# A change to a kernel

A Trainium2 kernel in raw Bass. Each change is traced through the code before it is run; then its result is given, and at the end why.

## The inputs

From the reference program:

~~~python
kernel_name = 'mk_dlrm_tower_d1_rec_r8_a5f555'
~~~

The reference program's inputs, by name, type and shape:

~~~text
dense_ctx: float32 [2048, 16]
ids: int32 [2048, 32]
tbl_0: float32 [1000, 64]
tbl_1: float32 [125000, 64]
tbl_2: float32 [1250, 64]
tbl_3: float32 [12500, 64]
tbl_4: float32 [12500, 64]
tbl_5: float32 [1250, 64]
tbl_6: float32 [1000, 64]
tbl_7: float32 [1000, 64]
tbl_8: float32 [12500, 64]
tbl_9: float32 [12500, 64]
tbl_10: float32 [125000, 64]
tbl_11: float32 [12500, 64]
tbl_12: float32 [125000, 64]
tbl_13: float32 [12500, 64]
tbl_14: float32 [1250, 64]
tbl_15: float32 [1000, 64]
tbl_16: float32 [1250, 64]
tbl_17: float32 [1250, 64]
tbl_18: float32 [12500, 64]
tbl_19: float32 [1000, 64]
tbl_20: float32 [12500, 64]
tbl_21: float32 [1000, 64]
tbl_22: float32 [1000, 64]
tbl_23: float32 [1000, 64]
tbl_24: float32 [1000, 64]
tbl_25: float32 [1000, 64]
tbl_26: float32 [1250, 64]
tbl_27: float32 [1250, 64]
tbl_28: float32 [1000, 64]
tbl_29: float32 [1000, 64]
tbl_30: float32 [1000, 64]
tbl_31: float32 [1000, 64]
W_top1: float32 [544, 512]
b_top1: float32 [512]
W_top2: float32 [512, 256]
b_top2: float32 [256]
W_top3: float32 [256, 1]
L0_rec_kernels: float32 [496, 64, 64]
~~~

## The kernel

This version passes the check below.

~~~python
import concourse.bass as bass
from concourse import mybir
from contextlib import ExitStack
P = 128
BATCH, FIELDS, DIM = 2048, 32, 64
DENSE = 16
N1, N2 = 512, 256
COUPLES = FIELDS // 2
TILE = 512
WIDTHS = [128, 384, 512, 512, 512]
TILES = len(WIDTHS)
GATHER_SLOTS = 8
XT_SLOTS = 20
FIRST_EXTRA = XT_SLOTS
EXTRAS = 4
Y_SLOTS = 3
GROUP_SLOTS = [4] * TILES
PROD_SLOTS = 8
SPLIT_WIDTH = 256
SETS = COUPLES // 4
QUADRANTS = 4
STRIPS = 32
J1, J2 = N1 // P, N2 // P
K_CHUNKS = [2, 4, 8, 8, 8, 8, 8, 8, 8, 8, 8, 8, 8, 8, 8, 8, 6]
def steps_of_tile():
    steps = []
    for k in range(COUPLES):
        if k == COUPLES - 1:
            steps += [("inner", SETS - 1, n) for n in range(3)]
        steps += [("pair", k, m) for m in range(k - k % 2)]
        if k % 4 == 0 and k:
            steps += [("inner", k // 4 - 1, n) for n in range(3)]
    return steps
def inner_units(s, n):
    a, b, c, d, e, f, g, h = range(8 * s, 8 * s + 8)
    return [((a, (c, d)), (h, (e, f))),
            ((c, (b, d)), (f, (e, g))),
            ((g, (e, h)), (b, (a, d)))][n]
def units_of(step):
    kind, k, m = step
    if kind == "pair":
        return (2 * k, (2 * m, 2 * m + 1)), (2 * k + 1, (2 * m, 2 * m + 1))
    return inner_units(k, m)
STEPS = steps_of_tile()
N_STEPS = len(STEPS)
UNITS = 2 * N_STEPS
CHUNK_STEPS = 2 * STRIPS
CHUNKS = -(-N_STEPS // CHUNK_STEPS)
PAIRS = FIELDS * (FIELDS - 1) // 2
assert sum(WIDTHS) == BATCH and 4 * UNITS // 2 >= PAIRS and sum(K_CHUNKS) == N_STEPS
def step_at(*step):
    return STEPS.index(step)
def k_chunk(d):
    c = 0
    while d >= sum(K_CHUNKS[:c + 1]):
        c += 1
    return c
def pack(t):
    return TILE // WIDTHS[t]
def step_columns(t):
    return 32 if WIDTHS[t] >= SPLIT_WIDTH else P
def groups(t):
    size = GROUP_SLOTS[t] * pack(t)
    return list(range(0, N_STEPS, size)) + [N_STEPS]
def group_number(t, d):
    return sum(len(groups(before)) - 1 for before in range(t)) + d // (GROUP_SLOTS[t] * pack(t))
def ends_chunk(t, g):
    end = groups(t)[g + 1]
    return end == N_STEPS or end % CHUNK_STEPS == 0
assert all(P % pack(t) == 0 and N_STEPS % pack(t) == 0 and CHUNK_STEPS % (GROUP_SLOTS[t] * pack(t)) == 0
           for t in range(TILES))
def unit_place(u):
    r = u % (QUADRANTS * STRIPS)
    return r % QUADRANTS, r // QUADRANTS
def last_step_of_couple(k):
    out = 0
    for d, (kind, a, b) in enumerate(STEPS):
        if kind == "pair" and k in (a, b) or kind == "inner" and a == k // 4:
            out = d
    return out
def first_step_of_couple(k):
    return min(d for d, (kind, a, _) in enumerate(STEPS) if kind == "pair" and a >= k)
def rowsets(t):
    return WIDTHS[t] // P
def first_block(t):
    return sum(WIDTHS[:t]) // P
def visits_ahead(t):
    return {1: [(0, 112), (2, 116)], 2: [(0, 100), (2, 112)]}.get(t, [(0, 84), (2, 100), (4, 116)])
def visits(t):
    early = {1: [(4, 4), (6, 14), (8, 26), (10, 44)], 2: [(4, 2), (6, 12), (8, 24), (10, 40)]}
    return early.get(t, [(6, 8), (8, 20), (10, 36)]) + [(12, 56), (14, 72)]
def mlp_steps(t):
    return (4, 4, 8, 12) if t == 1 else (4, 12, 20, 28)
def first_tile_work():
    work = {d: [] for d in range(N_STEPS)}
    p = pack(0)
    for k in range(COUPLES):
        d = first_step_of_couple(k)
        d = d if k <= 8 else d - 3 if k < COUPLES - 1 else step_at("inner", SETS - 1, 0) - 9
        work[d // p * p].append(("couple", 0, k))
    for s, d in enumerate((first_step_of_couple(4), step_at("inner", 1, 0) - 6, step_at("inner", 2, 0) - 8,
                           step_at("inner", SETS - 1, 0) - 7)):
        work[d // p * p].append(("extra", 0, s))
    for k, d in visits_ahead(1):
        work[d].append(("couples", 1, k))
    work[108].append(("fields", 0, 0))
    return work
def later_tile_work(t):
    work = {d: [] for d in range(N_STEPS)}
    p = pack(t)
    for d, what in zip(mlp_steps(t), (("mlp1", t - 1, 0), ("mlp1", t - 1, 1), ("mlp2", t - 1, 0), ("mlp3", t - 1, 0))):
        work[d].append(what)
    for k, d in visits(t):
        work[d // p * p].append(("couples", t, k))
    work[76].append(("fields", t, 0))
    if t + 1 < TILES:
        for k, d in visits_ahead(t + 1):
            work[d // p * p].append(("couples", t + 1, k))
    work[0].append(("extra", t, 0))
    for s in range(1, SETS):
        work[(step_at("inner", s - 1, 2) + 10) // p * p].append(("extra", t, s))
    return work
def plan(t):
    work = first_tile_work() if t == 0 else later_tile_work(t)
    order = []
    for d in range(N_STEPS):
        order += work[d]
        order.append(("step", t, d))
        if d + 1 in groups(t):
            g = groups(t).index(d + 1) - 1
            if g > 0:
                order.append(("sum", t, g - 1))
            elif t > 0:
                order.append(("sum", t - 1, len(groups(t - 1)) - 2))
    if t == TILES - 1:
        order.append(("sum", t, len(groups(t)) - 2))
        order += [("mlp1", t, 0), ("mlp1", t, 1), ("mlp2", t, 0), ("mlp3", t, 0)]
    return order
PLAN = [what for t in range(TILES) for what in plan(t)]
Y_ORDER = [what for what in PLAN if what[0] not in ("sum", "extra") and (what[0] != "step" or what[2] % pack(what[1]) == 0)]
Y_USES = {what: u for u, what in enumerate(Y_ORDER)}
def runs_of(t):
    runs, d = [], 0
    while d < N_STEPS:
        (kind, k, m), n = STEPS[d], 1
        if d % pack(t) < pack(t) - 1 and kind == "pair" and STEPS[d + 1] == ("pair", k, m + 1):
            n = 1 + (slot_of(t, m + 1) == slot_of(t, m) + 1)
        runs.append((d, n))
        d += n
    return runs
def y_use(kind, t, n):
    return Y_USES[(kind, t, n // pack(t) * pack(t) if kind == "step" else n)]
def copy_use(t, k):
    for what in [("couple", t, k)] + [("couples", t, k), ("couples", t, k - 1)]:
        if what in Y_USES:
            return Y_USES[what]
def act_uses_through(u):
    return sum(what[0] != "step" for what in Y_ORDER[:u + 1])
def copied(t, k):
    return act_uses_through(copy_use(t, k))
GATHER_LEAD = 56
STEPS_BEFORE = {}
_steps = 0
for _what in PLAN:
    STEPS_BEFORE[_what] = _steps
    _steps += _what[0] == "step"
FULL_STEPS = [0]
for _t in range(TILES):
    for _d in range(N_STEPS):
        FULL_STEPS.append(FULL_STEPS[-1] + WIDTHS[_t] / TILE)
def steps_before_gather(t, k, i):
    what = Y_ORDER[copy_use(t, k)]
    goal = FULL_STEPS[STEPS_BEFORE[what]] - GATHER_LEAD + i + 2 * rowsets(t) * (k - what[2])
    return sum(done <= goal for done in FULL_STEPS) - 1 if goal > 0 else 0
def slot_of(t, k):
    return (COUPLES * t + k) % XT_SLOTS
def slots_of(t, step):
    kind, k, m = step
    if kind == "pair":
        return slot_of(t, m), slot_of(t, m)
    return [(slot_of(t, 4 * k + 1), slot_of(t, 4 * k + 2)),
            (FIRST_EXTRA, FIRST_EXTRA + 2), (FIRST_EXTRA + 1, FIRST_EXTRA + 3)][m]
def tower_program(nc, dense, ids, tables, pair_k, w1, w1z, b1, w2, b2, w3, out):
    f32, i32 = mybir.dt.float32, mybir.dt.int32
    ACT = mybir.ActivationFunctionType
    ALU = mybir.AluOpType
    with ExitStack() as ctx:
        def sb(name, shape, dt=f32):
            return ctx.enter_context(nc.sbuf_tensor(name, shape, dt))
        def bank(name, shape):
            return ctx.enter_context(nc.psum_tensor(name, shape, f32))
        def sem(name):
            return ctx.enter_context(nc.semaphore(name))
        kw = sb("kw", [P, N_STEPS, P])
        xt = sb("xt", [P, XT_SLOTS + EXTRAS, TILE])
        prod = sb("prod", [P, PROD_SLOTS, 2 * TILE])
        rows = sb("rows", [P, GATHER_SLOTS, TILE // P, 2, DIM])
        h_in = sb("h_in", [P, CHUNKS, 2, TILE])
        z_rows = sb("z_rows", [P, TILE // P, 2, DIM])
        z_in = sb("z_in", [P, TILE])
        h1 = sb("h1", [P, J1, TILE])
        h2 = sb("h2", [P, J2, TILE])
        w1_sb = sb("w1_sb", [P, CHUNKS, 2, N1])
        w1z_sb = sb("w1z_sb", [P, N1])
        w2_sb = sb("w2_sb", [P, J1, N2])
        w3_sb = sb("w3_sb", [P, J2])
        b1_sb = sb("b1_sb", [P, J1])
        b2_sb = sb("b2_sb", [P, J2])
        ids_sb = sb("ids_sb", [P, BATCH // P, FIELDS], i32)
        ident = sb("ident", [P, P])
        ones_strip = sb("ones_strip", [P, 63])
        y_banks = [bank(f"y{i}", [P, 2, TILE]) for i in range(Y_SLOTS)]
        accs = bank("accs", [P, 2, TILE])
        first_ids_loaded = sem("first_ids_loaded")
        ids_loaded = sem("ids_loaded")
        ident_zeroed = sem("ident_zeroed")
        strip_zeroed = sem("strip_zeroed")
        consts_made = sem("consts_made")
        z_rows_zeroed = sem("z_rows_zeroed")
        k_loaded = [sem(f"k_loaded{c}") for c in range(len(K_CHUNKS))]
        gathered = [sem(f"gathered{s}") for s in range(GATHER_SLOTS)]
        extra_made = sem("extra_made")
        y_full = sem("y_full")
        y_read = sem("y_read")
        act_read = sem("act_read")
        half_read = sem("half_read")
        summed = sem("summed")
        acc_read = sem("acc_read")
        fields_summed = sem("fields_summed")
        fields_doubled = sem("fields_doubled")
        dense_loaded = sem("dense_loaded")
        small_loaded = sem("small_loaded")
        weights_loaded = sem("weights_loaded")
        out_stored = sem("out_stored")
        block = ctx.enter_context(nc.Block())
        def y_part(t, d, n=1):
            u, w, i = y_use("step", t, d), WIDTHS[t], d % pack(t)
            y = y_banks[u % Y_SLOTS][:, :, i * w:(i + n) * w]
            return y if n == 1 else y.rearrange("p h (s b) -> p s h b", s=n)
        def prod_part(t, d, n=1):
            w, i = WIDTHS[t], d % (GROUP_SLOTS[t] * pack(t))
            slot = PROD_SLOTS // 2 * (group_number(t, d) % 2) + i // pack(t)
            first = i % pack(t) * 2 * w
            part = prod[:, slot, first:first + 2 * n * w]
            return part.rearrange("p (h b) -> p h b", h=2) if n == 1 else part.rearrange("p (s h b) -> p s h b", s=n, h=2)
        def couple(t, k):
            return COUPLES * t + k
        def rows_in(n):
            return sum(16 * 2 * rowsets(m // COUPLES) for m in range(n % GATHER_SLOTS, n + 1, GATHER_SLOTS))
        @block.gpsimd
        def _(pool):
            pool.memset(ident[:], 0.0).then_inc(ident_zeroed, 1)
            pool.wait_ge(ident_zeroed, 1)
            pool.affine_select(out=ident[:], in_=ident[:], compare_op=ALU.not_equal, fill=1.0, base=0,
                               pattern=[[-1, P]], channel_multiplier=1).then_inc(consts_made, 1)
            pool.wait_ge(first_ids_loaded, 16)
            for t in range(TILES):
                if t == 1:
                    pool.wait_ge(ids_loaded, 16)
                for k in range(COUPLES):
                    n = couple(t, k)
                    s = n % GATHER_SLOTS
                    if n >= GATHER_SLOTS:
                        pool.wait_ge(y_full, copy_use(*divmod(n - GATHER_SLOTS, COUPLES)) + 1)
                        pool.wait_ge(fields_summed, n - GATHER_SLOTS + 1)
                    for h in range(2):
                        for c in range(rowsets(t)):
                            f = 2 * k + h
                            b = first_block(t) + c
                            steps = steps_before_gather(t, k, rowsets(t) * h + c) if t > 0 else 0
                            if steps > 0:
                                pool.wait_ge(y_read, steps)
                            pool.indirect_dma_start(
                                out=rows[:, s, c, h, :], out_offset=None, in_=tables[f],
                                in_offset=bass.IndirectOffsetOnAxis(ap=ids_sb[:, b, f:f + 1], axis=0)
                            ).then_inc(gathered[s], 16)
            for s in range(GATHER_SLOTS):
                pool.wait_ge(gathered[s], rows_in(COUPLES * TILES - GATHER_SLOTS + s))
        @block.sync
        def _(sp):
            sp.dma_start(ids_sb[:, 0:rowsets(0), :], ids[:, 0:rowsets(0), :]).then_inc(first_ids_loaded, 16)
            sp.dma_start(ids_sb[:, rowsets(0):, :], ids[:, rowsets(0):, :]).then_inc(ids_loaded, 16)
            first = 0
            for c, n in enumerate(K_CHUNKS):
                sp.dma_start(kw[:, first:first + n, :],
                             pair_k[:, first * P:(first + n) * P].rearrange("p (k e) -> p k e", e=P)
                             ).then_inc(k_loaded[c], 16)
                first += n
            sp.dma_start(b1_sb[:], b1).then_inc(small_loaded, 16)
            sp.dma_start(b2_sb[:], b2).then_inc(small_loaded, 16)
            sp.dma_start(w3_sb[:], w3).then_inc(small_loaded, 16)
            sp.dma_start(w1_sb[:], w1).then_inc(weights_loaded, 16)
            sp.dma_start(w1z_sb[:], w1z).then_inc(weights_loaded, 16)
            sp.dma_start(w2_sb[:], w2).then_inc(weights_loaded, 16)
            sp.wait_ge(z_rows_zeroed, 1)
            for t in range(TILES):
                if t > 0:
                    sp.wait_ge(y_full, y_use("fields", t - 1, 0) + 1)
                for half in range(2):
                    sp.dma_start(z_rows[:, 0:rowsets(t), half, FIELDS:FIELDS + DENSE],
                                 dense[:, first_block(t):first_block(t) + rowsets(t), :]).then_inc(dense_loaded, 16)
        @block.scalar
        def _(act):
            def copy_couples(t, k, count):
                u = copy_use(t, k)
                w = WIDTHS[t]
                act.wait_ge(y_full, u + 1)
                if couple(t, k) >= XT_SLOTS:
                    before, kb = divmod(couple(t, k) + count - 1 - XT_SLOTS, COUPLES)
                    act.wait_ge(y_read, N_STEPS * before + last_step_of_couple(kb) + 1)
                s = slot_of(t, k)
                nc.scalar.copy(xt[:, s:s + count, 0:w], y_banks[u % Y_SLOTS][:, 0:count, 0:w]).then_inc(act_read, 1)
            def make_extra(t, s):
                b, d, e = [slot_of(t, 4 * s + n) for n in range(3)]
                g = slot_of(t, 4 * s + 3)
                act.wait_ge(act_read, copied(t, 4 * s + 3))
                if s > 0:
                    act.wait_ge(y_read, N_STEPS * t + step_at("inner", s - 1, 2) + 1)
                elif t > 0:
                    act.wait_ge(y_read, N_STEPS * (t - 1) + step_at("inner", SETS - 1, 2) + 1)
                x0, x1, x2, x3 = range(FIRST_EXTRA, FIRST_EXTRA + EXTRAS)
                w = WIDTHS[t]
                nc.scalar.copy(xt[0:DIM, x0, 0:w], xt[DIM:P, b, 0:w]).then_inc(extra_made, 1)
                nc.scalar.copy(xt[0:DIM, x3, 0:w], xt[0:DIM, b, 0:w]).then_inc(extra_made, 1)
                nc.scalar.copy(xt[DIM:P, x0:x3 + 1:3, 0:w], xt[DIM:P, d:d + 1, 0:w].to_broadcast([DIM, 2, w])
                               ).then_inc(extra_made, 1)
                nc.scalar.copy(xt[0:DIM, x1:x2 + 1, 0:w], xt[0:DIM, e:e + 1, 0:w].to_broadcast([DIM, 2, w])
                               ).then_inc(extra_made, 1)
                nc.scalar.copy(xt[DIM:P, x2, 0:w], xt[0:DIM, g, 0:w]).then_inc(extra_made, 1)
                nc.scalar.copy(xt[DIM:P, x1, 0:w], xt[DIM:P, g, 0:w]).then_inc(extra_made, 1)
            def read_acc(t, c):
                act.wait_ge(summed, group_number(t, min(CHUNK_STEPS * (c + 1), N_STEPS) - 1) + 1)
                if t > 0:
                    act.wait_ge(y_full, y_use("mlp1", t - 1, 1) + 1)
                w = WIDTHS[t]
                nc.scalar.copy(h_in[:, c, :, 0:w], accs[:, :, 0:w]).then_inc(acc_read, 1)
            def read_fields(t):
                u = y_use("fields", t, 0)
                w = WIDTHS[t]
                act.wait_ge(y_full, u + 1)
                nc.scalar.copy(z_in[:, 0:w], y_banks[u % Y_SLOTS][:, 0, 0:w]).then_inc(act_read, 1)
            def read_mlp1(t, pair):
                u = y_use("mlp1", t, pair)
                w = WIDTHS[t]
                if t == 0 and pair == 0:
                    act.wait_ge(small_loaded, 48)
                elif pair == 0:
                    act.wait_ge(y_full, y_use("mlp2", t - 1, 0) + 1)
                    act.wait_ge(out_stored, 16 * t)
                act.wait_ge(y_full, u + 1)
                for h, done in enumerate((half_read, act_read)):
                    j = 2 * pair + h
                    nc.scalar.activation(h1[:, j, 0:w], y_banks[u % Y_SLOTS][:, h, 0:w], ACT.Relu,
                                         bias=b1_sb[:, j:j + 1]).then_inc(done, 1)
            def read_mlp2(t):
                u = y_use("mlp2", t, 0)
                w = WIDTHS[t]
                if t > 0:
                    act.wait_ge(y_full, y_use("mlp3", t - 1, 0) + 1)
                act.wait_ge(y_full, u + 1)
                for j, done in enumerate((half_read, act_read)):
                    nc.scalar.activation(h2[:, j, 0:w], y_banks[u % Y_SLOTS][:, j, 0:w], ACT.Relu,
                                         bias=b2_sb[:, j:j + 1]).then_inc(done, 1)
            def read_mlp3(t):
                u = y_use("mlp3", t, 0)
                w = WIDTHS[t]
                act.wait_ge(y_full, u + 1)
                nc.scalar.copy(h1[0:1, 0, 0:w], y_banks[u % Y_SLOTS][0:1, 0, 0:w]).then_inc(act_read, 1)
                act.wait_ge(act_read, act_uses_through(u))
                act.dma_start(out[0:1, P * first_block(t):P * first_block(t) + w], h1[0:1, 0, 0:w]
                              ).then_inc(out_stored, 16)
            for what, t, n in PLAN:
                if what == "couple":
                    copy_couples(t, n, 1)
                elif what == "couples":
                    copy_couples(t, n, 2)
                elif what == "extra":
                    make_extra(t, n)
                elif what == "sum" and ends_chunk(t, n):
                    read_acc(t, groups(t)[n] // CHUNK_STEPS)
                elif what == "fields":
                    read_fields(t)
                elif what == "mlp1":
                    read_mlp1(t, n)
                elif what == "mlp2":
                    read_mlp2(t)
                elif what == "mlp3":
                    read_mlp3(t)
            act.wait_ge(out_stored, 16 * TILES)
        @block.vector
        def _(dve):
            dve.memset(ones_strip[:], 0.0).then_inc(strip_zeroed, 1)
            dve.memset(z_rows[:], 0.0).then_inc(z_rows_zeroed, 1)
            dve.wait_ge(strip_zeroed, 1)
            dve.memset(ones_strip[:, STRIPS - 1:STRIPS], 1.0).then_inc(consts_made, 1)
            dve.wait_ge(z_rows_zeroed, 1)
            def field_sums(t, k):
                n = couple(t, k)
                dve.wait_ge(gathered[n % GATHER_SLOTS], rows_in(n))
                if k == 0 and t > 0:
                    dve.wait_ge(y_full, y_use("fields", t - 1, 0) + 1)
                nc.vector.reduce_sum(z_rows[:, 0:rowsets(t), 0, 2 * k:2 * k + 2],
                                     rows[:, n % GATHER_SLOTS, 0:rowsets(t), :, :], axis=mybir.AxisListType.X
                                     ).then_inc(fields_summed, 1)
                if k == COUPLES - 1:
                    dve.wait_ge(fields_summed, n + 1)
                    nc.vector.tensor_copy(z_rows[:, 0:rowsets(t), 1, 0:FIELDS], z_rows[:, 0:rowsets(t), 0, 0:FIELDS]
                                          ).then_inc(fields_doubled, 1)
            def multiply(t, d, n):
                g = group_number(t, d)
                w = WIDTHS[t]
                if d % pack(t) == 0:
                    dve.wait_ge(y_full, y_use("step", t, d) + 1)
                if g >= 2 and d in groups(t):
                    dve.wait_ge(summed, g - 1)
                if STEPS[d][0] == "inner" and STEPS[d][2] > 0:
                    dve.wait_ge(extra_made, 6 * (SETS * t + STEPS[d][1] + 1))
                m0, m1 = slots_of(t, STEPS[d])
                if n == 2:
                    x = xt[:, m0:m0 + 2, 0:w].rearrange("p s (h b) -> p s h b", h=1).to_broadcast([P, 2, 2, w])
                elif m0 == m1:
                    x = xt[:, m0:m0 + 1, 0:w].to_broadcast([P, 2, w])
                elif m0 < m1:
                    x = xt[:, m0:m1 + 1:m1 - m0, 0:w]
                nc.vector.tensor_tensor(prod_part(t, d, n), y_part(t, d, n), x, ALU.mult).then_inc(y_read, n)
            runs = [dict(runs_of(t)) for t in range(TILES)]
            for what, t, n in PLAN:
                if what == "couple":
                    field_sums(t, n)
                elif what == "couples":
                    for k in range(n, n + 2):
                        field_sums(t, k)
                elif what == "step" and n in runs[t]:
                    multiply(t, n, runs[t][n])
        @block.tensor
        def _(pe):
            def take_y(u):
                if u >= Y_SLOTS:
                    kind, t, d = Y_ORDER[u - Y_SLOTS]
                    if kind == "step":
                        pe.wait_ge(y_read, N_STEPS * t + d + pack(t))
                    else:
                        pe.wait_ge(act_read, act_uses_through(u - Y_SLOTS))
                return y_banks[u % Y_SLOTS]
            def transpose_couples(t, k, count):
                y = None
                for h in range(count):
                    n = couple(t, k + h)
                    s = n % GATHER_SLOTS
                    pe.wait_ge(gathered[s], rows_in(n))
                    if h == 0:
                        y = take_y(copy_use(t, k))
                    for c in range(rowsets(t)):
                        last = nc.tensor.transpose(y[:, h, P * c:P * c + P],
                                                   rows[:, s, c, :, :].rearrange("p h d -> p (h d)"), ident[:])
                last.then_inc(y_full, 1)
            def do_step(t, d):
                units = units_of(STEPS[d])
                pe.wait_ge(act_read, copied(t, max(units[0][0], units[1][0]) // 2))
                if t == 0 and (d == 0 or k_chunk(d) != k_chunk(d - 1)):
                    pe.wait_ge(k_loaded[k_chunk(d)], 16)
                if d % pack(t) == 0:
                    take_y(y_use("step", t, d))
                y = y_part(t, d)
                w = WIDTHS[t]
                size = step_columns(t)
                for first in range(0, P, size):
                    columns = slice(first, first + size)
                    for h in range(2):
                        part = slice(DIM * h, DIM * h + DIM)
                        last = nc.tensor.matmul(y[columns, h, :], kw[part, d, columns],
                                                xt[part, slot_of(t, units[h][0] // 2), 0:w], start=True, stop=True)
                if d % pack(t) == pack(t) - 1:
                    last.then_inc(y_full, 1)
            def sum_group(t, g):
                first, end = groups(t)[g:g + 2]
                c = CHUNKS * t + first // CHUNK_STEPS
                w = WIDTHS[t]
                if first % CHUNK_STEPS == 0 and c >= 1:
                    pe.wait_ge(acc_read, c)
                pe.wait_ge(y_read, N_STEPS * t + end)
                for u in range(2 * first, 2 * end):
                    q, s = unit_place(u)
                    for n in range(2):
                        part = slice(DIM * n, DIM * n + DIM)
                        last = nc.tensor.matmul(accs[32 * q:32 * q + 32, n, 0:w],
                                                ones_strip[part, STRIPS - 1 - s:2 * STRIPS - 1 - s],
                                                prod_part(t, u // 2)[part, u % 2, :], start=s == 0,
                                                stop=ends_chunk(t, g) and u >= 2 * end - QUADRANTS)
                last.then_inc(summed, 1)
            def transpose_fields(t):
                pe.wait_ge(fields_doubled, t + 1)
                pe.wait_ge(dense_loaded, 32 * (t + 1))
                y = take_y(y_use("fields", t, 0))
                for c in range(rowsets(t)):
                    last = nc.tensor.transpose(y[:, 0, P * c:P * c + P],
                                               z_rows[:, c, :, :].rearrange("p h d -> p (h d)"), ident[:])
                last.then_inc(y_full, 1)
            def mlp1(t, pair):
                if pair == 0:
                    if t == 0:
                        pe.wait_ge(weights_loaded, 48)
                    pe.wait_ge(act_read, act_uses_through(y_use("fields", t, 0)))
                    pe.wait_ge(acc_read, CHUNKS * (t + 1) - 1)
                w = WIDTHS[t]
                y = take_y(y_use("mlp1", t, pair))
                for h in range(2):
                    j = 2 * pair + h
                    for c in range(CHUNKS - 1):
                        for n in range(2):
                            nc.tensor.matmul(y[:, h, 0:w], w1_sb[:, c, n, j * P:(j + 1) * P], h_in[:, c, n, 0:w],
                                             start=c == 0 and n == 0, stop=False)
                for h in range(2):
                    part = slice(DIM * h, DIM * h + DIM)
                    j = 2 * pair + h
                    nc.tensor.matmul(y[:, h, 0:w], w1z_sb[part, j * P:(j + 1) * P], z_in[part, 0:w],
                                     start=False, stop=False)
                pe.wait_ge(acc_read, CHUNKS * (t + 1))
                for h in range(2):
                    j = 2 * pair + h
                    for n in range(2):
                        last = nc.tensor.matmul(y[:, h, 0:w], w1_sb[:, CHUNKS - 1, n, j * P:(j + 1) * P],
                                                h_in[:, CHUNKS - 1, n, 0:w], start=False, stop=n == 1)
                last.then_inc(y_full, 1)
            def mlp2(t):
                u = y_use("mlp2", t, 0)
                w = WIDTHS[t]
                for c in range(J1):
                    if c % 2 == 0:
                        pe.wait_ge(half_read, 3 * t + c // 2 + 1)
                    else:
                        pe.wait_ge(act_read, act_uses_through(y_use("mlp1", t, c // 2)))
                    if c == 0:
                        y = take_y(u)
                    for j in range(J2):
                        last = nc.tensor.matmul(y[:, j, 0:w], w2_sb[:, c, j * P:(j + 1) * P], h1[:, c, 0:w],
                                                start=c == 0, stop=c == J1 - 1)
                last.then_inc(y_full, 1)
            def mlp3(t):
                pe.wait_ge(half_read, 3 * t + 3)
                y = take_y(y_use("mlp3", t, 0))
                w = WIDTHS[t]
                for c in range(J2):
                    if c == J2 - 1:
                        pe.wait_ge(act_read, act_uses_through(y_use("mlp2", t, 0)))
                    last = nc.tensor.matmul(y[0:1, 0, 0:w], w3_sb[:, c:c + 1], h2[:, c, 0:w],
                                            start=c == 0, stop=c == J2 - 1)
                last.then_inc(y_full, 1)
            pe.wait_ge(consts_made, 2)
            for what, t, n in PLAN:
                if what == "couple":
                    transpose_couples(t, n, 1)
                elif what == "couples":
                    transpose_couples(t, n, 2)
                elif what == "step":
                    do_step(t, n)
                elif what == "sum":
                    sum_group(t, n)
                elif what == "fields":
                    transpose_fields(t)
                elif what == "mlp1":
                    mlp1(t, n)
                elif what == "mlp2":
                    mlp2(t)
                elif what == "mlp3":
                    mlp3(t)
def kernel(**inputs):
    import numpy as np
    import concourse.bacc as bacc
    from concourse.bass_utils import run_bass_kernel_spmd
    f32 = mybir.dt.float32
    nc = bacc.Bacc("TRN2", target_bir_lowering=False, num_devices=1)
    arrays = {}
    def dram_in(name, a):
        a = np.ascontiguousarray(a)
        arrays[name] = a
        return nc.dram_tensor(name, a.shape, mybir.dt.from_np(a.dtype), kind="ExternalInput").ap()
    ids = np.asarray(inputs["ids"]).reshape(BATCH // P, P, FIELDS).transpose(1, 0, 2)
    dense = np.asarray(inputs["dense_ctx"]).reshape(BATCH // P, P, DENSE).transpose(1, 0, 2)
    index = {}
    for i in range(FIELDS):
        for j in range(i + 1, FIELDS):
            index[(i, j)] = len(index)
    pair_k = np.asarray(inputs["L0_rec_kernels"])
    w_top1 = np.asarray(inputs["W_top1"])
    k = np.zeros((P, N_STEPS, P), pair_k.dtype)
    w1 = np.zeros((CHUNKS, 2, P, N1), w_top1.dtype)
    for d, step in enumerate(STEPS):
        for h, (i, targets) in enumerate(units_of(step)):
            u = 2 * d + h
            q, s = unit_place(u)
            for n, f in enumerate(targets):
                pair = index[(min(i, f), max(i, f))]
                k[DIM * h:DIM * h + DIM, d, DIM * n:DIM * n + DIM] = pair_k[pair] if i < f else pair_k[pair].T
                w1[u // (QUADRANTS * STRIPS), n, 32 * q + s] = w_top1[FIELDS + pair]
    w1z = np.zeros((P, N1), w_top1.dtype)
    for half in (0, DIM):
        w1z[half:half + FIELDS] = w_top1[:FIELDS]
        w1z[half + FIELDS:half + FIELDS + DENSE] = w_top1[FIELDS + PAIRS:]
    args = [
        dram_in("dense", dense),
        dram_in("ids", ids),
        [dram_in(f"tbl_{f}", np.asarray(inputs[f"tbl_{f}"])) for f in range(FIELDS)],
        dram_in("pair_k", k.reshape(P, N_STEPS * P)),
        dram_in("w1", w1.transpose(2, 0, 1, 3)),
        dram_in("w1z", w1z),
        dram_in("b1", np.asarray(inputs["b_top1"]).reshape(J1, P).T),
        dram_in("w2", np.asarray(inputs["W_top2"]).reshape(J1, P, N2).transpose(1, 0, 2)),
        dram_in("b2", np.asarray(inputs["b_top2"]).reshape(J2, P).T),
        dram_in("w3", np.asarray(inputs["W_top3"]).reshape(J2, P).T),
        nc.dram_tensor("out", (1, BATCH), f32, kind="ExternalOutput").ap(),
    ]
    tower_program(nc, *args)
    r = run_bass_kernel_spmd(nc, [arrays], core_ids=[0])
    return r.results[0]["out"].reshape(BATCH, 1)
~~~

## The check

Each version is built for the chip and then run in the instruction-level simulator with its race detector on. The run must end, and the outputs must be finite and agree with the reference within bounds. A version can fail by a data race, a semaphore race, a deadlock, NaN or inf, wrong values, a read of memory that it has not written, or a refusal by the build. The simulator fills memory that was never written with NaN and refuses most reads of bytes that still belong to an earlier tile.

## Change 1, to the kernel above

~~~diff
--- before.py
+++ after.py
@@ -9,8 +9,9 @@
 TILE = 512
 WIDTHS = [128, 384, 512, 512, 512]
 TILES = len(WIDTHS)
-GATHER_SLOTS = 8
-XT_SLOTS = 20
+GATHER_SLOTS = 7
+XT_SLOTS = 18
+HALF_SLOTS = 2
 FIRST_EXTRA = XT_SLOTS
 EXTRAS = 4
 Y_SLOTS = 3
@@ -84,11 +85,31 @@
     return WIDTHS[t] // P
 def first_block(t):
     return sum(WIDTHS[:t]) // P
-def visits_ahead(t):
-    return {1: [(0, 112), (2, 116)], 2: [(0, 100), (2, 112)]}.get(t, [(0, 84), (2, 100), (4, 116)])
-def visits(t):
-    early = {1: [(4, 4), (6, 14), (8, 26), (10, 44)], 2: [(4, 2), (6, 12), (8, 24), (10, 40)]}
-    return early.get(t, [(6, 8), (8, 20), (10, 36)]) + [(12, 56), (14, 72)]
+JOIN_MARGIN = 3
+JOIN_SPACING = 2.5
+JOIN_LEAD = 5
+FIRST_SPLITS = [(0, 100), (0, 104), (0, 110), (0, 116), (1, 1), (1, 4), (1, 9), (1, 14), (1, 20)]
+FIRST_JOINS = [(0, 108), (0, 112), (0, 120), (0, 123), (1, 4), (1, 8), (1, 13), (1, 18), (1, 24)]
+def full_steps(t, d):
+    return (N_STEPS * sum(WIDTHS[:t]) + d * WIDTHS[t]) / TILE
+def join_at(t, k):
+    if t == 1 and k < len(FIRST_JOINS):
+        return full_steps(*FIRST_JOINS[k])
+    d = first_step_of_couple(k) if k < COUPLES - 1 else step_at("inner", SETS - 1, 0) - 6
+    at = full_steps(t, d) - JOIN_MARGIN
+    return at if k == COUPLES - 1 else min(at, join_at(t, k + 1) - JOIN_SPACING)
+def split_at(t, k):
+    if t == 1 and k < len(FIRST_SPLITS):
+        return full_steps(*FIRST_SPLITS[k])
+    return join_at(t, k) - JOIN_LEAD
+def moves_of(t):
+    moves = {d: [] for d in range(N_STEPS)}
+    events = [(at(u, k), what, u, k) for u in range(1, TILES) for k in range(COUPLES)
+              for what, at in (("split", split_at), ("join", join_at))]
+    for at, what, u, k in sorted(events):
+        if full_steps(t, 0) <= at < full_steps(t, N_STEPS):
+            moves[int((at - full_steps(t, 0)) * TILE / WIDTHS[t] + 1e-6)].append((what, u, k))
+    return moves
 def mlp_steps(t):
     return (4, 4, 8, 12) if t == 1 else (4, 12, 20, 28)
 def first_tile_work():
@@ -101,30 +122,24 @@
     for s, d in enumerate((first_step_of_couple(4), step_at("inner", 1, 0) - 6, step_at("inner", 2, 0) - 8,
                            step_at("inner", SETS - 1, 0) - 7)):
         work[d // p * p].append(("extra", 0, s))
-    for k, d in visits_ahead(1):
-        work[d].append(("couples", 1, k))
     work[108].append(("fields", 0, 0))
     return work
 def later_tile_work(t):
     work = {d: [] for d in range(N_STEPS)}
-    p = pack(t)
     for d, what in zip(mlp_steps(t), (("mlp1", t - 1, 0), ("mlp1", t - 1, 1), ("mlp2", t - 1, 0), ("mlp3", t - 1, 0))):
         work[d].append(what)
-    for k, d in visits(t):
-        work[d // p * p].append(("couples", t, k))
-    work[76].append(("fields", t, 0))
-    if t + 1 < TILES:
-        for k, d in visits_ahead(t + 1):
-            work[d // p * p].append(("couples", t + 1, k))
+    work[108].append(("fields", t, 0))
     work[0].append(("extra", t, 0))
-    for s in range(1, SETS):
-        work[(step_at("inner", s - 1, 2) + 10) // p * p].append(("extra", t, s))
+    for n in range(1, SETS):
+        joined = int((join_at(t, 4 * n + 3) - full_steps(t, 0)) * TILE / WIDTHS[t])
+        work[max(step_at("inner", n - 1, 2) + 10, joined + 1)].append(("extra", t, n))
     return work
 def plan(t):
     work = first_tile_work() if t == 0 else later_tile_work(t)
+    moves = moves_of(t)
     order = []
     for d in range(N_STEPS):
-        order += work[d]
+        order += work[d] + moves[d]
         order.append(("step", t, d))
         if d + 1 in groups(t):
             g = groups(t).index(d + 1) - 1
@@ -137,7 +152,8 @@
         order += [("mlp1", t, 0), ("mlp1", t, 1), ("mlp2", t, 0), ("mlp3", t, 0)]
     return order
 PLAN = [what for t in range(TILES) for what in plan(t)]
-Y_ORDER = [what for what in PLAN if what[0] not in ("sum", "extra") and (what[0] != "step" or what[2] % pack(what[1]) == 0)]
+Y_ORDER = [what for what in PLAN if what[0] in ("couple", "fields", "mlp1", "mlp2", "mlp3")
+           or what[0] == "step" and what[2] % pack(what[1]) == 0]
 Y_USES = {what: u for u, what in enumerate(Y_ORDER)}
 def runs_of(t):
     runs, d = [], 0
@@ -150,27 +166,17 @@
     return runs
 def y_use(kind, t, n):
     return Y_USES[(kind, t, n // pack(t) * pack(t) if kind == "step" else n)]
-def copy_use(t, k):
-    for what in [("couple", t, k)] + [("couples", t, k), ("couples", t, k - 1)]:
-        if what in Y_USES:
-            return Y_USES[what]
+def move_number(t, k):
+    return COUPLES * (t - 1) + k
 def act_uses_through(u):
     return sum(what[0] != "step" for what in Y_ORDER[:u + 1])
-def copied(t, k):
-    return act_uses_through(copy_use(t, k))
-GATHER_LEAD = 56
-STEPS_BEFORE = {}
-_steps = 0
-for _what in PLAN:
-    STEPS_BEFORE[_what] = _steps
-    _steps += _what[0] == "step"
+GATHER_LEAD = 48
 FULL_STEPS = [0]
 for _t in range(TILES):
     for _d in range(N_STEPS):
         FULL_STEPS.append(FULL_STEPS[-1] + WIDTHS[_t] / TILE)
 def steps_before_gather(t, k, i):
-    what = Y_ORDER[copy_use(t, k)]
-    goal = FULL_STEPS[STEPS_BEFORE[what]] - GATHER_LEAD + i + 2 * rowsets(t) * (k - what[2])
+    goal = split_at(t, k) - GATHER_LEAD + i
     return sum(done <= goal for done in FULL_STEPS) - 1 if goal > 0 else 0
 def slot_of(t, k):
     return (COUPLES * t + k) % XT_SLOTS
@@ -181,7 +187,7 @@
     return [(slot_of(t, 4 * k + 1), slot_of(t, 4 * k + 2)),
             (FIRST_EXTRA, FIRST_EXTRA + 2), (FIRST_EXTRA + 1, FIRST_EXTRA + 3)][m]
 def tower_program(nc, dense, ids, tables, pair_k, w1, w1z, b1, w2, b2, w3, out):
-    f32, i32 = mybir.dt.float32, mybir.dt.int32
+    f32, i32, u16 = mybir.dt.float32, mybir.dt.int32, mybir.dt.uint16
     ACT = mybir.ActivationFunctionType
     ALU = mybir.AluOpType
     with ExitStack() as ctx:
@@ -196,10 +202,12 @@
         prod = sb("prod", [P, PROD_SLOTS, 2 * TILE])
         rows = sb("rows", [P, GATHER_SLOTS, TILE // P, 2, DIM])
         h_in = sb("h_in", [P, CHUNKS, 2, TILE])
-        z_rows = sb("z_rows", [P, TILE // P, 2, DIM])
+        split = sb("split", [P, HALF_SLOTS, 4 * TILE // P, P], u16)
+        halves = sb("halves", [P, HALF_SLOTS, 4 * TILE // P, P], u16)
+        z_rows = sb("z_rows", [P, 2, TILE // P, 2, DIM])
         z_in = sb("z_in", [P, TILE])
         h1 = sb("h1", [P, J1, TILE])
-        h2 = sb("h2", [P, J2, TILE])
+        h2 = h1[:, 0:J2, :]
         w1_sb = sb("w1_sb", [P, CHUNKS, 2, N1])
         w1z_sb = sb("w1z_sb", [P, N1])
         w2_sb = sb("w2_sb", [P, J1, N2])
@@ -228,7 +236,10 @@
         acc_read = sem("acc_read")
         fields_summed = sem("fields_summed")
         fields_doubled = sem("fields_doubled")
-        dense_loaded = sem("dense_loaded")
+        dense_loaded = [sem(f"dense_loaded{i}") for i in range(2)]
+        rows_split = sem("rows_split")
+        transposed = sem("transposed")
+        joined = sem("joined")
         small_loaded = sem("small_loaded")
         weights_loaded = sem("weights_loaded")
         out_stored = sem("out_stored")
@@ -261,7 +272,11 @@
                     n = couple(t, k)
                     s = n % GATHER_SLOTS
                     if n >= GATHER_SLOTS:
-                        pool.wait_ge(y_full, copy_use(*divmod(n - GATHER_SLOTS, COUPLES)) + 1)
+                        before, kb = divmod(n - GATHER_SLOTS, COUPLES)
+                        if before == 0:
+                            pool.wait_ge(y_full, y_use("couple", 0, kb) + 1)
+                        else:
+                            pool.wait_ge(rows_split, move_number(before, kb) + 1)
                         pool.wait_ge(fields_summed, n - GATHER_SLOTS + 1)
                     for h in range(2):
                         for c in range(rowsets(t)):
@@ -292,28 +307,55 @@
             sp.dma_start(w1_sb[:], w1).then_inc(weights_loaded, 16)
             sp.dma_start(w1z_sb[:], w1z).then_inc(weights_loaded, 16)
             sp.dma_start(w2_sb[:], w2).then_inc(weights_loaded, 16)
-            sp.wait_ge(z_rows_zeroed, 1)
-            for t in range(TILES):
-                if t > 0:
-                    sp.wait_ge(y_full, y_use("fields", t - 1, 0) + 1)
-                for half in range(2):
-                    sp.dma_start(z_rows[:, 0:rowsets(t), half, FIELDS:FIELDS + DENSE],
-                                 dense[:, first_block(t):first_block(t) + rowsets(t), :]).then_inc(dense_loaded, 16)
+            for t in range(1, TILES):
+                for k in range(COUPLES):
+                    i = move_number(t, k)
+                    slot, r = i % HALF_SLOTS, 2 * rowsets(t)
+                    sp.wait_ge(rows_split, i + 1)
+                    if i >= 1:
+                        sp.wait_ge(transposed, 16 * i)
+                    if i >= HALF_SLOTS:
+                        sp.wait_ge(joined, i - HALF_SLOTS + 1)
+                    sp.dma_start_transpose(halves[:, slot, 0:r, :],
+                                           split[:, slot, 0:r, :].rearrange("p c d -> p (c d)")
+                                           ).then_inc(transposed, 16)
+            sp.wait_ge(transposed, 16 * COUPLES * (TILES - 1))
         @block.scalar
         def _(act):
-            def copy_couples(t, k, count):
-                u = copy_use(t, k)
-                w = WIDTHS[t]
+            def load_dense(t):
+                for half in range(2):
+                    act.dma_start(z_rows[:, t % 2, 0:rowsets(t), half, FIELDS:FIELDS + DENSE],
+                                  dense[:, first_block(t):first_block(t) + rowsets(t), :]
+                                  ).then_inc(dense_loaded[t % 2], 16)
+            def copy_couple(k):
+                u = y_use("couple", 0, k)
+                w = WIDTHS[0]
                 act.wait_ge(y_full, u + 1)
-                if couple(t, k) >= XT_SLOTS:
-                    before, kb = divmod(couple(t, k) + count - 1 - XT_SLOTS, COUPLES)
+                nc.scalar.copy(xt[:, slot_of(0, k), 0:w], y_banks[u % Y_SLOTS][:, 0, 0:w]).then_inc(act_read, 1)
+            def split_rows(t, k):
+                n, i, r = couple(t, k), move_number(t, k), 2 * rowsets(t)
+                words = rows[:, n % GATHER_SLOTS, 0:rowsets(t), :, :].rearrange("p c h d -> p (c h d)").bitcast(u16)
+                act.wait_ge(gathered[n % GATHER_SLOTS], rows_in(n))
+                if i >= HALF_SLOTS:
+                    act.wait_ge(transposed, 16 * (i - HALF_SLOTS + 1))
+                nc.scalar.copy(split[:, i % HALF_SLOTS, 0:r, :].rearrange("p (s c) d -> p s (c d)", s=2),
+                               words.rearrange("p (n s) -> p s n", s=2)).then_inc(rows_split, 1)
+            def join_halves(t, k):
+                n, i, r, w = couple(t, k), move_number(t, k), 2 * rowsets(t), WIDTHS[t]
+                act.wait_ge(transposed, 16 * (i + 1))
+                if n >= XT_SLOTS:
+                    before, kb = divmod(n - XT_SLOTS, COUPLES)
                     act.wait_ge(y_read, N_STEPS * before + last_step_of_couple(kb) + 1)
-                s = slot_of(t, k)
-                nc.scalar.copy(xt[:, s:s + count, 0:w], y_banks[u % Y_SLOTS][:, 0:count, 0:w]).then_inc(act_read, 1)
+                nc.scalar.copy(xt[:, slot_of(t, k), 0:w].bitcast(u16).rearrange("p (n s) -> p s n", s=2),
+                               halves[:, i % HALF_SLOTS, 0:r, :].rearrange("p (s c) d -> p s (c d)", s=2)
+                               ).then_inc(joined, 1)
             def make_extra(t, s):
                 b, d, e = [slot_of(t, 4 * s + n) for n in range(3)]
                 g = slot_of(t, 4 * s + 3)
-                act.wait_ge(act_read, copied(t, 4 * s + 3))
+                if t == 0:
+                    act.wait_ge(act_read, act_uses_through(y_use("couple", 0, 4 * s + 3)))
+                else:
+                    act.wait_ge(joined, move_number(t, 4 * s + 3) + 1)
                 if s > 0:
                     act.wait_ge(y_read, N_STEPS * t + step_at("inner", s - 1, 2) + 1)
                 elif t > 0:
@@ -338,6 +380,8 @@
                 u = y_use("fields", t, 0)
                 w = WIDTHS[t]
                 act.wait_ge(y_full, u + 1)
+                if t + 2 < TILES:
+                    load_dense(t + 2)
                 nc.scalar.copy(z_in[:, 0:w], y_banks[u % Y_SLOTS][:, 0, 0:w]).then_inc(act_read, 1)
             def read_mlp1(t, pair):
                 u = y_use("mlp1", t, pair)
@@ -369,11 +413,16 @@
                 act.wait_ge(act_read, act_uses_through(u))
                 act.dma_start(out[0:1, P * first_block(t):P * first_block(t) + w], h1[0:1, 0, 0:w]
                               ).then_inc(out_stored, 16)
+            act.wait_ge(z_rows_zeroed, 1)
+            for t in range(2):
+                load_dense(t)
             for what, t, n in PLAN:
                 if what == "couple":
-                    copy_couples(t, n, 1)
-                elif what == "couples":
-                    copy_couples(t, n, 2)
+                    copy_couple(n)
+                elif what == "split":
+                    split_rows(t, n)
+                elif what == "join":
+                    join_halves(t, n)
                 elif what == "extra":
                     make_extra(t, n)
                 elif what == "sum" and ends_chunk(t, n):
@@ -397,15 +446,15 @@
             def field_sums(t, k):
                 n = couple(t, k)
                 dve.wait_ge(gathered[n % GATHER_SLOTS], rows_in(n))
-                if k == 0 and t > 0:
-                    dve.wait_ge(y_full, y_use("fields", t - 1, 0) + 1)
-                nc.vector.reduce_sum(z_rows[:, 0:rowsets(t), 0, 2 * k:2 * k + 2],
+                if k == 0 and t > 1:
+                    dve.wait_ge(y_full, y_use("fields", t - 2, 0) + 1)
+                nc.vector.reduce_sum(z_rows[:, t % 2, 0:rowsets(t), 0, 2 * k:2 * k + 2],
                                      rows[:, n % GATHER_SLOTS, 0:rowsets(t), :, :], axis=mybir.AxisListType.X
                                      ).then_inc(fields_summed, 1)
                 if k == COUPLES - 1:
                     dve.wait_ge(fields_summed, n + 1)
-                    nc.vector.tensor_copy(z_rows[:, 0:rowsets(t), 1, 0:FIELDS], z_rows[:, 0:rowsets(t), 0, 0:FIELDS]
-                                          ).then_inc(fields_doubled, 1)
+                    nc.vector.tensor_copy(z_rows[:, t % 2, 0:rowsets(t), 1, 0:FIELDS],
+                                          z_rows[:, t % 2, 0:rowsets(t), 0, 0:FIELDS]).then_inc(fields_doubled, 1)
             def multiply(t, d, n):
                 g = group_number(t, d)
                 w = WIDTHS[t]
@@ -422,14 +471,13 @@
                     x = xt[:, m0:m0 + 1, 0:w].to_broadcast([P, 2, w])
                 elif m0 < m1:
                     x = xt[:, m0:m1 + 1:m1 - m0, 0:w]
+                else:
+                    x = xt[:, m1:m0 + 1:m0 - m1, 0:w][:, ::-1, :]
                 nc.vector.tensor_tensor(prod_part(t, d, n), y_part(t, d, n), x, ALU.mult).then_inc(y_read, n)
             runs = [dict(runs_of(t)) for t in range(TILES)]
             for what, t, n in PLAN:
-                if what == "couple":
+                if what in ("couple", "split"):
                     field_sums(t, n)
-                elif what == "couples":
-                    for k in range(n, n + 2):
-                        field_sums(t, k)
                 elif what == "step" and n in runs[t]:
                     multiply(t, n, runs[t][n])
         @block.tensor
@@ -442,21 +490,21 @@
                     else:
                         pe.wait_ge(act_read, act_uses_through(u - Y_SLOTS))
                 return y_banks[u % Y_SLOTS]
-            def transpose_couples(t, k, count):
-                y = None
-                for h in range(count):
-                    n = couple(t, k + h)
-                    s = n % GATHER_SLOTS
-                    pe.wait_ge(gathered[s], rows_in(n))
-                    if h == 0:
-                        y = take_y(copy_use(t, k))
-                    for c in range(rowsets(t)):
-                        last = nc.tensor.transpose(y[:, h, P * c:P * c + P],
-                                                   rows[:, s, c, :, :].rearrange("p h d -> p (h d)"), ident[:])
+            def transpose_couple(k):
+                slot = k % GATHER_SLOTS
+                pe.wait_ge(gathered[slot], rows_in(k))
+                y = take_y(y_use("couple", 0, k))
+                for c in range(rowsets(0)):
+                    last = nc.tensor.transpose(y[:, 0, P * c:P * c + P],
+                                               rows[:, slot, c, :, :].rearrange("p h d -> p (h d)"), ident[:])
                 last.then_inc(y_full, 1)
             def do_step(t, d):
                 units = units_of(STEPS[d])
-                pe.wait_ge(act_read, copied(t, max(units[0][0], units[1][0]) // 2))
+                k = max(units[0][0], units[1][0]) // 2
+                if t == 0:
+                    pe.wait_ge(act_read, act_uses_through(y_use("couple", 0, k)))
+                else:
+                    pe.wait_ge(joined, move_number(t, k) + 1)
                 if t == 0 and (d == 0 or k_chunk(d) != k_chunk(d - 1)):
                     pe.wait_ge(k_loaded[k_chunk(d)], 16)
                 if d % pack(t) == 0:
@@ -490,11 +538,11 @@
                 last.then_inc(summed, 1)
             def transpose_fields(t):
                 pe.wait_ge(fields_doubled, t + 1)
-                pe.wait_ge(dense_loaded, 32 * (t + 1))
+                pe.wait_ge(dense_loaded[t % 2], 32 * (t // 2 + 1))
                 y = take_y(y_use("fields", t, 0))
                 for c in range(rowsets(t)):
                     last = nc.tensor.transpose(y[:, 0, P * c:P * c + P],
-                                               z_rows[:, c, :, :].rearrange("p h d -> p (h d)"), ident[:])
+                                               z_rows[:, t % 2, c, :, :].rearrange("p h d -> p (h d)"), ident[:])
                 last.then_inc(y_full, 1)
             def mlp1(t, pair):
                 if pair == 0:
@@ -549,9 +597,7 @@
             pe.wait_ge(consts_made, 2)
             for what, t, n in PLAN:
                 if what == "couple":
-                    transpose_couples(t, n, 1)
-                elif what == "couples":
-                    transpose_couples(t, n, 2)
+                    transpose_couple(n)
                 elif what == "step":
                     do_step(t, n)
                 elif what == "sum":
~~~

### Trace

1. Hunks in order.
 - Constants: GATHER_SLOTS 8→7, XT_SLOTS 20→18, HALF_SLOTS=2.
 - visits/visits_ahead are replaced by join_at, split_at and moves_of; the plan gains ("split",t,k) and ("join",t,k) and loses "couples".
 - The fields step moves to 108; the extras move behind the joins.
 - Y_ORDER keeps only couple, fields, mlp and step; steps_before_gather now uses split_at.
 - Buffers: split and halves (u16) are new, z_rows is doubled, h2 becomes a view of h1.
 - Semaphores: rows_split, transposed and joined are new; dense_loaded becomes two.
 - Pool: the reuse wait is on y_full (tile 0) or rows_split.
 - SP issues DMA transposes; ACT loads dense, splits and joins.
 - DVE: field_sums by tile parity, and a reversed slice for m0 > m1. PE: transpose_couple for tile 0 only, and do_step waits on joined.

2. Space, bytes per partition: kw 63488, xt 22·2048=45056, prod 32768, rows 14336, h_in 8192, split 8192, halves 8192, z_rows 4096, z_in 2048, h1 8192, w1 8192, w1z 2048, w2 4096, small vectors 32, ids 2048, ident 512, strip 252. The sum is 211740. The Trainium skill's SBUF page gives about 208 KiB usable, so about 1,100 bytes remain. It fits.

3. Schedule. STEPS starts: couple 3 at 2, 4 at 4, inner0 8, 5 at 11, 6 at 15, 7 at 21, 8 at 27, inner1 35, 12 at 66, inner2 78, 13 at 81, 14 at 93, inner3 107, 15 at 110; N=124.
 - Tile bases in full steps are 0, 31, 124, 248, 372.
 - Tile 1 joins: 27, 28, 30, 30.75, 34, 37, 40.75, 44.5, 49, 56.5, 62.5, 70, 77.5, 88.75, 97.75, 103.75. Splits: 25, 26, 27.5, 29, 31.75, 34, …, 98.75.
 - Tile 2 joins: 115, 117.5, 120, 122.5, 125, 132, …, 214, 222, with splits 5 earlier.
 - Both sequences rise, across the tile border too. At the tie 34, "join" sorts before "split".
 - Each join stands before its first PE step: (1,4) at d=4, (1,5) at 8 before 11, (1,8) at 24 before 27.

4. Do the extras wait for a join that ACT has still to issue? `joined = int(...)` has no 1e-6 term, while moves_of has one, and work[d] precedes moves[d]. For (1,15): 103.75−31=72.75, times 512 over 384 is exactly 97, so the extra stands at 98, after the join. (1,7): 13.5 gives 18, extra at 20. (1,11): 39 gives 52, extra at 53. All values are dyadic. Extra s=0 at d=0 follows join (t,3), issued in the preceding tile.

5. Half-buffer ring. Split i waits `16 * (i - HALF_SLOTS + 1)`, so transpose i−2 has finished reading its slot. Transpose i waits `rows_split i+1`, `16*i` and `joined i-1`. Split i therefore depends on join i−4, which precedes it in the plan (split (1,4) at 31.75 needs only join (1,0) at 27). Only SP transposes, so there is one transpose stream and the Trainium skill's DMA page's demand on two transpose streams does not arise; in this kernel each transpose also waits for the full count of the one before. The shared semaphore has one increment batch in flight.

6. Values through the split. split holds blocks s·rowsets+c, each 128 samples by 128 halfwords; transposing gives [hd, s·rowsets+c, sample], and join puts (c, sample) and s back. ACT computes in fp32, and integers below 65536 are exact there. The dtype is 2 bytes and the destination SBUF. The layout returns the original bits.

7. xt with 18 slots. Couples 16 and 17 land in unused slots. Join (1,2), n=18, waits y_read ≥ 111 (couple 0 last used at step 110) from plan position 120. Join (2,2) at tile 1 position 118 waits for (1,0), step 110. Every such step precedes the join in the plan. Wrap: t=1, k=0 gives slots 17 and 0, m0 > m1, covered by the new `else` slice 0:18:17 reversed. The wrap is handled.

8. h2 over h1. read_mlp2 writes h1[0:2] after y_full of mlp2, when all four chunks are read. read_mlp3 writes after y_full of mlp3. The next read_mlp1 waits `out_stored, 16 * t`, which follows mlp3's y_full. No overlap remains.

9. z_rows. Tile t+2's dense load follows y_full of fields t; field_sums for t>1 waits `y_full` of fields t−2. The dense totals 32·(t//2+1) are full counts per parity. fields at 108 needs split (t,15), at 93 in a full-width tile. Closed.

10. Row slots with 7. The gather of n waits for n−7's reader (y_full or rows_split) and `fields_summed, n - GATHER_SLOTS + 1`. In-loop readers wait `gathered[n % GATHER_SLOTS], rows_in(n)`, slot and count from the same n. Those agree.

11. Does the closing wait on the Pool queue still agree? The unchanged lines are `for s in range(GATHER_SLOTS): pool.wait_ge(gathered[s], rows_in(COUPLES * TILES - GATHER_SLOTS + s))`. With 8 slots the argument was 72+s, and 72 mod 8 = 0, so it named slot s. Now it is 73+s, and 73 mod 7 = 3: gathered[s] is held against the total of slot (s+3) mod 7.
 - Slot totals, in units of 32 (one couple adds 32·rowsets; rowsets 1, 3, 4, 4, 4):
 - slots 0 and 1: 3 couples of tile 0, 2 of tile 1, 7 later: 3+6+28=37;
 - slot 2: 2+9+28=39;
 - slot 3: 3, 10; 17, 24, 31; 38, 45, 52, 59, 66, 73: 2+9+24=35;
 - slots 4, 5 and 6: 2+6+28=36.
 The sum is 256 = 16·(1+3+4+4+4), so the counts are complete.

12. The seven waits: s=0 asks 35 and has 37; s=1 asks 36 and has 37; s=2 asks 36 and has 39. At s=3, rows_in(76) sums 6, 13; 20, 27; 34, 41, 48, 55, 62, 69, 76 = 36, that is 1152, while gathered[3] ends at 35·32 = 1120. Only the gathers of slot 3 increment that semaphore, and all have been issued by then. The wait can never be met, so the Pool stream never ends.

13. Weighing. No order, space or value fault was found on the way: the u16 ring, the aliased h2 and the wrapped slots are all closed by waits. The Pool engine's last waits name the wrong slot once the count no longer divides 80, and gathered[3] stays 32 short on every schedule. The other engines should finish their work, and the run should then stop with Pool blocked: a hang.

Verdict before the run: it deadlocks (chance of passing: 3 in 100).

### Result

The version failed with a semaphore race.

~~~text
SemaphoreRace: Pool (I-2174) waits for semaphore $123 gathered0 >= 1120, which can be met by Pool (I-2073) (incremented it to 1072), Pool (I-2077) (incremented it to 1088), Pool (I-2081) (incremented it to 1104), Pool (I-2085) (incremented it to 1120) and also by Pool (I-2089) (incremented it to 1136), Pool (I-2093) (incremented it to 1152), Pool (I-2097) (incremented it to 1168), Pool (I-2101) (incremented it to 1184): on hardware the wait may pass after either.
~~~

## Trying a fix

Steps 11 and 12 found this fault. The message shows its first sign: `gathered0` is asked for 1120, which is 35 times 32, but ends at 1184, which is 37 times 32. The repair must take slot and total from one couple number.

~~~diff
--- before.py
+++ after.py
@@ -290,6 +290,6 @@
                                 in_offset=bass.IndirectOffsetOnAxis(ap=ids_sb[:, b, f:f + 1], axis=0)
                             ).then_inc(gathered[s], 16)
-            for s in range(GATHER_SLOTS):
-                pool.wait_ge(gathered[s], rows_in(COUPLES * TILES - GATHER_SLOTS + s))
+            for n in range(COUPLES * TILES - GATHER_SLOTS, COUPLES * TILES):
+                pool.wait_ge(gathered[n % GATHER_SLOTS], rows_in(n))
         @block.sync
         def _(sp):
~~~

Couples 73 to 79 cover the slots 3, 4, 5, 6, 0, 1, 2 once each, and each wait now asks for its semaphore's final total: 1120 for `gathered[3]`, 1184 for `gathered[0]`. No increment remains beyond a count, and none is missing. The patch adds no buffer and no semaphore. The risk left is a second fault in the transpose ring or the reversed slice that the first stop hid; the waits there look closed. Chance of passing: 85 in 100.

The patched version passed the check.

The run confirms that taking slot and total from one couple number removes the reported race, and that no hang or second fault shows in the simulator; the patched version was not run on a chip. The patch cures the fault: each closing wait now asks for its slot's final total. It gives up no overlap and no part of the change, and no other place needs mending.

## Why change 1 failed

The deciding rule is the check's: a DMA's increment that a wait does not count must be ordered after the wait or after the counted increments. Couple 77's eight gathers are ordered neither way, and `pool.wait_ge(y_read, steps)` only spaces their issue. The Trainium skill's DMA page supports this: DMAs in flight on one semaphore can fill each other's count. Before the change, 72+s lay in slot s, so each threshold was a final total.

A chip would be harmed too. The early pass at s=0 only weakens the closing drain, but s=3 asks 1152 of a semaphore that ends at 1120, so by the code's arithmetic Pool never finishes (not run).

The trace in hindsight. Step 12 had the right lines and numbers, but passed over "s=0 asks 35 and has 37" as satisfied. It assumed without checking that a surplus is harmless. `for h in range(2)` and `for c in range(rowsets(t))` issue eight unordered increments of 16 for couple 77, which take the count from 1056 to 1184, so a wait for 1120 falls inside that batch. The waits at s=1 (1152 of 1184) and s=2 (1152 of 1248) fall inside batches as well.

Step 13 then ranked the hang first as certain, though three earlier waits in the same loop were already ambiguous and the check names semaphore races as failures.

The unreachable wait at s=3 is real arithmetic, and s=4 to 6 also ask more than their slots reach. That hang was not seen in a run; the patched version does not have it, because the same two replaced lines remove it.

To carry over. When a ring's slot count changes, recompute every wait that pairs a slot index with a separately computed count. A threshold below the final total is a semaphore race if a DMA's increment that it does not count is ordered neither after the wait nor after the counted increments, as inside a batch of unordered DMAs; one above the final total is a hang.
